# Expert weight loads ordered by the experts that received tokens: turn, place and load tables for the four-place weight ring

A Trainium2 kernel in raw Bass, reviewed for correctness before it was run.

## The reference

~~~python
import numpy as np
import jax
import jax.numpy as jnp
def _softmax(x, axis=-1):
    return jax.nn.softmax(x, axis=axis)
def _gelu(x):
    return jax.nn.gelu(x, approximate=True)
def _silu(x):
    return jax.nn.silu(x)
def _sigmoid(x):
    return jax.nn.sigmoid(x)
def _layernorm(x, axis=-1, eps=1e-05):
    m = jnp.mean(x, axis=axis, keepdims=True)
    v = jnp.var(x, axis=axis, keepdims=True)
    return (x - m) / jnp.sqrt(v + eps)
def _scatter_add(tgt, idx, src, axis=0):
    return tgt.at[idx].add(src)
def _segment_sum(src, seg, n):
    return jax.ops.segment_sum(src, seg, n)
kernel_name = 'mk_cond_resid_d2_seqx_r2_4a87ed'
def setup_inputs(seed: int=0):
    np.random.seed(seed)
    _w = jnp.asarray
    def _rec_inputs():
        import jax
        import jax.numpy as jnp
        _rk = jax.random.key(seed)
        x = -0.000125 + 0.9999 * jax.random.normal(jax.random.fold_in(_rk, 1), (4, 1024, 512), jnp.float32)
        _lenS = 1024 - jax.random.randint(jax.random.fold_in(_rk, 7), (4,), 0, max(1, 1024 // 4) + 1, jnp.int32)
        _lenS2 = 1024 - jax.random.randint(jax.random.fold_in(_rk, 8), (4,), 0, max(1, 1024 // 4) + 1, jnp.int32)
        cond_1024 = 0.00513981 + 1.0024 * jax.random.normal(jax.random.fold_in(_rk, 11), (4, 512), jnp.float32)
        return (x, cond_1024)
    x, cond_1024 = _rec_inputs()
    def _L0_cond_setup():
        import jax, jax.numpy as jnp
        import numpy as np
        IN_FEATURES = 512
        OUT_FEATURES = 512
        BATCH = 32
        SEQ = 512
        EPS = 1e-08
        key = jax.random.key(seed)
        k1, k2, k3 = jax.random.split(key, 3)
        Efou = jax.random.normal(k1, (BATCH, SEQ, IN_FEATURES), dtype=jnp.float32)
        y = jax.random.normal(k2, (BATCH, IN_FEATURES), dtype=jnp.float32)
        weight = jax.random.normal(k3, (IN_FEATURES, OUT_FEATURES), dtype=jnp.float32)
        return {'Efou': Efou, 'y': y, 'weight': weight}
    _L0_cond_all = _L0_cond_setup()
    _L0_cond_in = {k: v for k, v in _L0_cond_all.items() if k in ('weight',)}
    del _L0_cond_all
    def _L1_cond_setup():
        import jax, jax.numpy as jnp
        import numpy as np
        D, HS, HE, E, K = (512, 1024, 512, 8, 2)
        B, T = (4, 512)
        N_SHARED = 1
        key = jax.random.key(seed)
        ks = jax.random.split(key, 9)
        g = lambda k, shape, s: jax.random.normal(k, shape, jnp.float32) * s
        return {'x': g(ks[0], (B, T, D), 1.0), 't_emb': g(ks[1], (B, D), 1.0), 'router_W': g(ks[2], (2 * D, E), 0.01), 'router_bias': jnp.zeros((E,), jnp.float32), 'w1': g(ks[3], (D, HS), 0.02), 'w3': g(ks[4], (D, HS), 0.02), 'w2': g(ks[5], (HS, D), 0.02), 'W1e': g(ks[6], (E, D, HE), 0.02), 'W2e': g(ks[7], (E, HE, D), 0.02)}
    _L1_cond_all = _L1_cond_setup()
    _L1_cond_in = {k: v for k, v in _L1_cond_all.items() if k in ('router_W', 'router_bias', 'w1', 'w3', 'w2', 'W1e', 'W2e')}
    del _L1_cond_all
    return {'x': x, 'cond_1024': cond_1024, 'L0_cond_weight': _L0_cond_in['weight'], 'L1_cond_router_W': _L1_cond_in['router_W'], 'L1_cond_router_bias': _L1_cond_in['router_bias'], 'L1_cond_w1': _L1_cond_in['w1'], 'L1_cond_w3': _L1_cond_in['w3'], 'L1_cond_w2': _L1_cond_in['w2'], 'L1_cond_W1e': _L1_cond_in['W1e'], 'L1_cond_W2e': _L1_cond_in['W2e']}
def reference(x, cond_1024, L0_cond_weight, L1_cond_router_W, L1_cond_router_bias, L1_cond_w1, L1_cond_w3, L1_cond_w2, L1_cond_W1e, L1_cond_W2e):
    import jax
    import jax.numpy as jnp
    def _L0_cond_ref(Efou, y, weight):
        import jax, jax.numpy as jnp
        import numpy as np
        IN_FEATURES = 512
        OUT_FEATURES = 512
        BATCH = 32
        SEQ = 512
        EPS = 1e-08
        scale = 1.0 / np.sqrt(np.float32(weight.shape[0]))
        ys = y * scale
        d = jax.lax.rsqrt(jnp.einsum('bi,io->bo', ys * ys, weight * weight) + EPS)
        out = jnp.einsum('bsi,io->bso', Efou * ys[:, None, :], weight) * d[:, None, :]
        return out
    def _L1_cond_ref(x, t_emb, router_W, router_bias, w1, w3, w2, W1e, W2e):
        import jax, jax.numpy as jnp
        import numpy as np
        D, HS, HE, E, K = (512, 1024, 512, 8, 2)
        B, T = (4, 512)
        N_SHARED = 1
        Bb, Tt, C = x.shape
        xf = x.reshape(-1, C)
        tf = jnp.broadcast_to(t_emb[:, None, :], (Bb, Tt, C)).reshape(-1, C)
        N = xf.shape[0]
        shared = jax.nn.silu(xf @ w1) * (xf @ w3) @ w2
        s = jax.nn.sigmoid((jnp.concatenate([xf, tf], axis=-1) @ router_W).astype(jnp.float32))
        sel_scores = s + router_bias
        _, topk_idx = jax.lax.top_k(sel_scores, K)
        s_sel = jnp.take_along_axis(s, topk_idx, axis=1)
        denom = s_sel.sum(axis=1, keepdims=True)
        gates = jnp.where(denom > 1e-09, s_sel / (denom + 1e-09), 1.0 / K).astype(x.dtype)
        combine = jnp.zeros((N, E), x.dtype).at[jnp.arange(N)[:, None], topk_idx].add(gates)
        h = jax.nn.gelu(jnp.einsum('nc,ech->enh', xf, W1e), approximate=False)
        y = jnp.einsum('enh,ehc->enc', h, W2e)
        routed = jnp.einsum('ne,enc->nc', combine, y)
        return ((shared + routed) / (N_SHARED + K)).reshape(Bb, Tt, C)
    x = x + _L0_cond_ref(x, cond_1024, L0_cond_weight)
    x = x + _L1_cond_ref(x, cond_1024, L1_cond_router_W, L1_cond_router_bias, L1_cond_w1, L1_cond_w3, L1_cond_w2, L1_cond_W1e, L1_cond_W2e)
    return x
_drawn_inputs = setup_inputs
def setup_inputs(seed=0):
    import zlib
    import numpy as np
    out = dict(_drawn_inputs(seed))
    spreads = {'L1_cond_router_bias': (0.0, 0.769)}
    factors = {'L1_cond_router_W': 19.985}
    for name, (base, spread) in spreads.items():
        noise = np.random.default_rng([zlib.crc32(name.encode()), seed]).standard_normal(out[name].shape)
        drawn = base * np.exp(spread * noise) if base else spread * noise
        out[name] = jnp.asarray(drawn.astype(out[name].dtype))
    for name, factor in factors.items():
        out[name] = (out[name] * factor).astype(out[name].dtype)
    return out
~~~

## The kernel before

This version passed the check below.

Parts that the change does not touch are left out, as marked.

~~~python
import numpy as np
import concourse.bass as bass
from concourse import mybir
from concourse.alu_op_type import AluOpType as ALU
from contextlib import ExitStack
FP32 = mybir.dt.float32
FP32R = mybir.dt.float32r
INT32 = mybir.dt.int32
ACT = mybir.ActivationFunctionType
AX = mybir.AxisListType
P = 128
BATCH, SEQ, D = 4, 1024, 512
TOK = BATCH * SEQ
DC = D // P
HS = 1024
HC = HS // P
HE = 512
E = 8
K = 2
BLK = 512
NBLK = TOK // BLK
SUB = BLK // P
NT = TOK // P
RING = 4
TILES = -(-(K * TOK // P + E - 1) // RING) * RING
PAIR = 2
SLOTS = TILES * P
PADROWS = P
EPS = 1e-8
THIRD = 1.0 / 3.0
PIECE = 1024
HALF = DC * D
EP = E * 2 * HALF // PIECE
WRING = 4
HRING = 2 * WRING
EBLK = 2
KIB = 1024
C_ID, C_TRI, C_ONE, C_THR, C_REV, C_TIX, C_END = 0, 128, 256, 384, 416, 424, 424 + TILES
def shared_moe_kernel(nc, xT, w0, condT, router_w, router_b, shared_w, expert_w, consts, tokid, padslots, padrows, out):
    ctx = ExitStack()
    with ctx:
# ... lines 42 to 44 left out
        def sem(name):
            return ctx.enter_context(nc.semaphore(name))
# ... lines 47 to 79 left out
        at = [200.0]
        def small(name, shape, dt=FP32):
            n = 1
            for s in shape:
# ... lines 84 to 86 left out
            assert base + at[0] * KIB <= nc.sbuf_usable_end
            return t
        cst = small("cst", [C_END])
        ident, tri, ones = cst[:, C_ID:C_ID + P], cst[:, C_TRI:C_TRI + P], cst[:, C_ONE:C_ONE + P]
        rw = small("rw", [2 * DC, E])
        rb = small("rb", [E])
        cnd = small("cnd", [DC, BATCH])
        mod = small("mod", [DC, BATCH])
        modsq = small("modsq", [DC, BATCH])
        dvar = small("dvar", [DC, BATCH])
        dtmp = small("dtmp", [DC, BATCH])
        dsc = small("dsc", [DC, BATCH])
        rconst = small("rconst", [BATCH, E])
        score = small("score", [NT, E])
        tid = small("tid", [NT], INT32)
        rec = small("rec", [K, NT, 2], INT32)
        sadr = small("sadr", [K, NT], INT32)
        slot = small("slot", [TILES, 2], INT32)
        etab = small("etab", [TILES], INT32)
        eplace = small("eplace", [TILES], INT32)
        ends = small("ends", [E], INT32)
        e8 = small("e8", [6, E])
        s32 = small("s32", [8, NT])
        six = [small(f"six{k}", [1], INT32) for k in range(RING)]
        bank = [ctx.enter_context(nc.psum_tensor(f"bank{i}", [P, 512], FP32)) for i in range(8)]
        lin_ps, tok_ps, misc_ps, logit_ps = bank[0:2], bank[2:4], bank[6], bank[7]
        a_ps, b_ps, o_ps = bank[0:2], bank[2:4], bank[4:8]
        rank_ps = bank[0]
        xt_ps, h_ps, ht_ps, y_ps = bank[0:2], bank[2:4], bank[4:6], bank[6:8]
        x1t_d = nc.dram_tensor("x1t_d", [NBLK, P, DC, BLK], FP32)
        x1_d = nc.dram_tensor("x1_d", [TOK + PADROWS, D], FP32)
        xs_d = nc.dram_tensor("xs_d", [SLOTS, D], FP32)
        we_d = nc.dram_tensor("we_d", [EP, P, 2, PIECE], FP32R)
        slots_d = nc.dram_tensor("slots_d", [SLOTS, 2], INT32)
        small_in = sem("small_in")
        cond_in, w0_in = sem("cond_in"), sem("w0_in")
        pads_in = sem("pads_in")
        xin_in = [sem(f"xin_in{j}") for j in range(2)]
        wraw_in = [sem(f"wraw_in{j}") for j in range(2)]
        xh_ready, xl_ready = sem("xh_ready"), sem("xl_ready")
        wmh_ready, wml_ready = sem("wmh_ready"), sem("wml_ready")
        prep = sem("prep")
        misc_done = sem("misc_done")
        root = sem("root")
        lin_done = sem("lin_done")
        x1t_done = sem("x1t_done")
        tok_done = sem("tok_done")
        x1_done = sem("x1_done")
        x1t_out = [sem(f"x1t_out{j}") for j in range(2)]
        x1_out = [sem(f"x1_out{j}") for j in range(2)]
        w_high, w_split = sem("w_high"), sem("w_split")
        logit_done, score_done = sem("logit_done"), sem("score_done")
        ab_done, sil_done = sem("ab_done"), sem("sil_done")
        gm_done = sem("gm_done")
        gh_ready, gl_ready = sem("gh_ready"), sem("gl_ready")
        down_done, o_done = sem("down_done"), sem("o_done")
        xres_in, out_stored = sem("xres_in"), sem("out_stored")
        step = sem("step")
        mask_done, rank_mm, rank_done = sem("mask_done"), sem("rank_mm"), sem("rank_done")
        sadr_done, listed, slots_in, etab_done = sem("sadr_done"), sem("listed"), sem("slots_in"), sem("etab_done")
        er_in = [sem(f"er_in{j}") for j in range(2)]
        eh_ready, el_ready = sem("eh_ready"), sem("el_ready")
        ehl_out = [sem(f"ehl_out{j}") for j in range(2)]
        we_in = [sem(f"we_in{i}") for i in range(HRING)]
        weights_in = sem("weights_in")
        rows_in = [sem(f"rows_in{j}") for j in range(2)]
        staged = [sem(f"staged{j}") for j in range(2)]
        issue = sem("issue")
        ixc = sem("ixc")
        xg_in = [sem(f"xg_in{j}") for j in range(2)]
        tx_done, th_done, mm1_done, mm2_done = sem("tx_done"), sem("th_done"), sem("mm1_done"), sem("mm2_done")
        xgth_done, hidth_done = sem("xgth_done"), sem("hidth_done")
        xgt_done, hid_done, hidt_done = sem("xgt_done"), sem("hid_done"), sem("hidt_done")
        ys_done = sem("ys_done")
        added = sem("added")
        block = ctx.enter_context(nc.Block())
        @block.sync
        def _(sp):
# ... lines 165 to 171 left out
            sp.dma_start(xin[:, 0], xT[0]).then_inc(xin_in[0], 16)
            sp.dma_start(cst[:, :], consts).then_inc(small_in, 16)
            sp.dma_start(rb[:, :], router_b).then_inc(small_in, 16)
            sp.dma_start(tid[:, :], tokid).then_inc(small_in, 16)
# ... lines 176 to 181 left out
            def swap_x(n, j, source):
                sp.wait_ge(x1t_done, 4 * n + 4 + 2)
                sp.dma_start(x1t_d[bass.ds(n, 1)].rearrange("a p c t -> p (a c) t"), x1t[:, j]).then_inc(x1t_out[j], 16)
                sp.wait_ge(xh_ready, 4 * n + 4)
                sp.dma_start(xin[:, j], source).then_inc(xin_in[j], 16)
            with sp.Fori(0, NBLK // 2 - 1) as h:
                for j in range(2):
                    n = 2 * h + j
                    swap_x(n, j, xT[bass.ds(n + 2, 1)].rearrange("a p c t -> p (a c) t"))
                    sp.wait_ge(w_split, n + 1)
                    sp.dma_start(wraw[:, j, :], shared_w[bass.ds(n + 2, 1)].rearrange("a p n -> p (a n)")).then_inc(wraw_in[j], 16)
            for j in range(2):
                n = NBLK - 2 + j
# ... lines 195 to 206 left out
            def load_res(n):
                sp.wait_ge(o_done, 4 * n)
                sp.dma_start(xres[:, :, :], x1_d[bass.ds(n * BLK, BLK), :].rearrange("(s p) d -> p s d", p=P)).then_inc(xres_in, 16)
            def store_out(n):
                sp.wait_ge(o_done, 4 * n + 4)
                sp.dma_start(out[bass.ds(n * BLK, BLK), :].rearrange("(s p) d -> p s d", p=P), outst[:, :, :]).then_inc(out_stored, 16)
            def load_x1t(n, j):
                sp.wait_ge(xh_ready, 4 * (NBLK + n + 1))
                sp.wait_ge(xl_ready, 4 * (NBLK + n + 1))
                sp.dma_start(xin[:, j], x1t_d[bass.ds(n + 2, 1)].rearrange("a p c t -> p (a c) t")).then_inc(xin_in[j], 16)
            load_x1t(0, 0)
            load_res(0)
# ... lines 219 to 221 left out
            def move_piece(n, hc, more=True):
                q = HC * (n - EBLK) + hc
                j = hc % 2
                if more:
                    sp.wait_ge(ehl_out[1 - j], 16 * (HC // 2 * (n - EBLK) + (hc + 1) // 2) + 16)
                    sp.dma_start(eraw[:, 1 - j, 1], expert_w[bass.ds(q + 1, 1)].rearrange("a p n -> p (a n)")).then_inc(er_in[1 - j], 16)
                sp.wait_ge(el_ready, q + 1)
                sp.dma_start(we_d[bass.ds(q, 1)].rearrange("a p s n -> p (a s) n").bitcast(FP32),
                             ehl[:, j].bitcast(FP32)).then_inc(ehl_out[j], 16)
            def middle_block(n, j, last=False):
                for hc in range(HC):
                    move_piece(n, hc, not (last and hc == HC - 1))
                    if hc == 1:
                        store_out(n - 1)
                        load_res(n)
                    if hc == 5:
                        load_x1t(n, j)
            with sp.Fori(EBLK // 2, NBLK // 2 - 2) as h:
                for j in range(2):
                    middle_block(2 * h + j, j)
            middle_block(NBLK - 4, 0)
            middle_block(NBLK - 3, 1, True)
            def load_weight(i):
                sp.dma_start(we[:, i // 2 % WRING, i % 2].rearrange("p h s c n -> p h s (c n)").bitcast(FP32),
                             we_d[2 * i:2 * i + 2].rearrange("h p s n -> p h s n").bitcast(FP32)).then_inc(we_in[i % HRING], 16)
            def weight_loaded(i):
                sp.wait_ge(we_in[i % HRING], 16 * (i // HRING) + 16)
                sp.sem_inc(weights_in, 1)
            for j in range(2):
                sp.wait_ge(ehl_out[j], 16 * EP // 2 + 16)
            load_weight(0)
            for n in (NBLK - 2, NBLK - 1):
                store_out(n - 1)
                load_res(n)
            weight_loaded(0)
            sp.wait_ge(ab_done, HC * NBLK)
            for i in range(1, 5):
                load_weight(i)
            store_out(NBLK - 1)
            for i in range(5, HRING):
                load_weight(i)
            for i in range(1, HRING):
                weight_loaded(i)
            for e in range(WRING, E):
                sp.wait_ge(mm2_done, sp.value_load(ends[0:1, e - WRING:e - WRING + 1], min_val=0, max_val=TILES) + 1)
                load_weight(2 * e)
                load_weight(2 * e + 1)
                weight_loaded(2 * e)
                weight_loaded(2 * e + 1)
            sp.wait_ge(pads_in, 48)
            sp.wait_ge(out_stored, 16 * NBLK)
            sp.wait_ge(added, 16 * TILES)
        @block.tensor
        def _(pe):
            pe.sem_inc(lin_done, 1)
            pe.sem_inc(tok_done, 5)
            pe.sem_inc(mm2_done, 1)
            pe.wait_ge(prep, 4)
            pe.wait_ge(small_in, 64)
            for o in range(DC):
                for c in range(DC):
                    pe.matmul(misc_ps[:, o * BATCH:(o + 1) * BATCH], w0sq[:, c, o * P:(o + 1) * P], modsq[:, c, :],
                              start=(c == 0), stop=(c == DC - 1))
            for b in range(BATCH):
                for c in range(DC):
                    last = pe.matmul(misc_ps[:, 16 + b * E:16 + (b + 1) * E], condb[:, c, b, :], rw[:, DC + c, :],
                                     start=(c == 0), stop=(c == DC - 1))
            last.then_inc(misc_done, 1)
            def linear(n, wb, j):
                for o in range(DC):
                    pe.wait_ge(x1t_done, 4 * n + o + 1)
                    for c in range(DC):
# ... lines 294 to 298 left out
                        last = pe.matmul(lin_ps[o % 2][:, :], w_lo, xh[:, j, c, :], start=False, stop=(c == DC - 1))
                    last.then_inc(lin_done, 1)
            def by_token(n, j):
                pe.wait_ge(x1t_done, 4 * n + DC + 2)
                for s in range(SUB):
# ... lines 304 to 307 left out
                    for o in range(DC):
                        last = pe.transpose(tok_ps[s % 2][:, o * P:(o + 1) * P], x1t[:, j, o, s * P:(s + 1) * P], ident)
                    last.then_inc(tok_done, 1)
            with pe.Fori(0, NBLK // 4) as i:
                for k in range(4):
# ... lines 313 to 318 left out
            def up(n, hc, j):
# ... lines 320 to 323 left out
                for ps, m in ((a_ps, 0), (b_ps, 1)):
                    for c in range(DC):
# ... lines 326 to 328 left out
                        last = pe.matmul(ps[hc % 2][:, :], w_lo, xh[:, j, c, :], start=False, stop=(c == DC - 1))
                last.then_inc(ab_done, 1)
            def down(n, hc):
                q = HC * n + hc
# ... lines 333 to 336 left out
                for s in range(SUB):
# ... lines 338 to 340 left out
                    last = pe.matmul(o_ps[s][:, :], g_lo, w2h[:, hc, :], start=False, stop=(hc == HC - 1))
                last.then_inc(down_done, 1)
            def shared_block(n, j):
                for hc in range(HC):
# ... lines 345 to 358 left out
            for hc in range(HC):
# ... lines 360 to 364 left out
                if hc == 5:
                    pe.wait_ge(mask_done, 1)
                    pe.wait_ge(gm_done, HC + hc - 1 + 1 + 2)
                    pe.matmul(rank_ps[:, 0:NT * E], tri, rt[:, 4, :], start=True, stop=True)
                    pe.matmul(rank_ps[:, NT * E:2 * NT * E], ones, rt[:, 4, :], start=True, stop=True).then_inc(rank_mm, 1)
                    pe.wait_ge(rank_done, 1)
            with pe.Fori(1, NBLK // 2) as h:
                for j in range(2):
                    shared_block(2 * h + j, j)
            def transpose_x(t, k, turn):
                if k % PAIR == 0:
                    pe.wait_ge(xg_in[k // PAIR % 2], 16 * turn + 16)
                pe.wait_ge(xgt_done, t + 1)
                for c in range(DC):
                    last = pe.transpose(xt_ps[k % 2][:, c * P:(c + 1) * P], xg[:, k % RING, c * P:(c + 1) * P], ident)
                last.then_inc(tx_done, 1)
            def transpose_h(t, k):
                pe.wait_ge(hid_done, t + 1 + 2)
                pe.wait_ge(hidt_done, t + 1)
                for c in range(DC):
                    last = pe.transpose(ht_ps[k % 2][:, c * P:(c + 1) * P], hid[:, k % 2, c * P:(c + 1) * P], ident)
                last.then_inc(th_done, 1)
            def product(ps, high, low, place, m):
                for c in range(DC):
                    w_hi, w_lo = (we[:, bass.ds(place, 1), m, c // 2, part, c % 2, :].rearrange("p a n -> p (a n)") for part in range(2))
                    pe.matmul(ps, high[:, c, :], w_hi, start=(c == 0), stop=False)
                    pe.matmul(ps, high[:, c, :], w_lo, start=False, stop=False)
                    last = pe.matmul(ps, low[:, c, :], w_hi, start=False, stop=(c == DC - 1))
                return last
            def expert_of(t):
                return (pe.value_load(etab[0:1, bass.ds(t, 1)], min_val=0, max_val=E - 1),
                        pe.value_load(eplace[0:1, bass.ds(t, 1)], min_val=0, max_val=WRING - 1))
            def matmul1(t, k):
                e, place = expert_of(t)
                pe.wait_ge(weights_in, 2 * e + 1)
                pe.wait_ge(xgt_done, t + 1 + 2)
                pe.wait_ge(hid_done, t + 1)
                product(h_ps[k % 2][:, :], xgth[:, k % 2], xgtl[:, k % 2], place, 0).then_inc(mm1_done, 1)
            def matmul2(t, k):
                e, place = expert_of(t)
                pe.wait_ge(weights_in, 2 * e + 2)
                pe.wait_ge(hidt_done, t + 1 + 2)
                pe.wait_ge(ys_done, t + 1)
                product(y_ps[k % 2][:, :], hidth[:, k % 2], hidtl[:, k % 2], place, 1).then_inc(mm2_done, 1)
            pe.wait_ge(etab_done, 3)
            pe.wait_ge(gm_done, HC * NBLK - 1 + 2)
            transpose_x(0, 0, 0)
            down(NBLK - 1, HC - 1)
            pe.wait_ge(gm_done, HC * NBLK + 2)
            matmul1(0, 0)
            transpose_x(1, 1, 0)
            pe.wait_ge(o_done, SUB * NBLK)
            transpose_h(0, 0)
            with pe.Fori(0, TILES // RING - 1) as i:
                for k in range(1, RING + 1):
                    t = RING * i + k
                    matmul1(t, k)
                    transpose_x(t + 1, k + 1, i + (k + 1) // RING)
                    matmul2(t - 1, k - 1)
                    transpose_h(t, k)
            for t in range(TILES - RING + 1, TILES):
                matmul1(t, t)
                if t + 1 < TILES:
# ... lines 428 to 432 left out
        def _(act):
# ... lines 434 to 439 left out
            def weight_high(b, wb, i):
                act.wait_ge(lin_done, 4 * DC * i + 1)
                for c in range(DC):
                    act.activation(wmh[:, wb, c, :], w0s[:, c, :], ACT.Copy,
                                   scale=mod[:, c, bass.ds(b, 1)]).then_inc(wmh_ready, 1)
            def by_token(n, turn, j):
                act.wait_ge(x1_out[j], 16 * turn + 16)
                for s in range(SUB):
                    act.wait_ge(tok_done, 4 * n + s + 1 + 5)
                    act.activation(x1tok[:, j, s, :], tok_ps[s % 2][:, :], ACT.Copy).then_inc(x1_done, 1)
                act.wait_ge(x1_done, SUB * n + SUB + 2)
                act.dma_start(x1_d[bass.ds(n * BLK, BLK), :].rearrange("(s p) d -> p s d", p=P), x1tok[:, j]).then_inc(x1_out[j], 16)
            act.wait_ge(xin_in[0], 16)
            for c in range(DC):
# ... lines 454 to 481 left out
            def hidden_high(n, hc):
                act.wait_ge(gm_done, HC * n + hc + 1 + 2)
                act.activation(gh[:, hc % 2, :], gm[:, hc % 2, :], ACT.Copy).then_inc(gh_ready, 1)
            def next_high(n, hc, j, turn):
                if hc == 2:
                    act.wait_ge(xin_in[(j + 1) % 2], 16 * turn + 16)
                    act.wait_ge(ab_done, HC * n)
                if 2 <= hc < 2 + DC:
                    x_high((j + 1) % 2, hc - 2)
            def block_steps(n, j, turn):
                for hc in range(HC):
                    gate(n, hc)
# ... lines 494 to 502 left out
            block_steps(1, 1, NBLK // 2 + 1)
            def middle_steps(n, j, turn):
                for hc in range(HC):
                    gate(n, hc)
# ... lines 507 to 513 left out
            block_steps(NBLK - 2, 0, NBLK - 1)
            def load_rows(t, k, turn):
                j = k // PAIR % 2
                act.wait_ge(staged[j], 16 * turn + 16)
                act.dma_start(xg[:, k % RING:k % RING + PAIR, :],
                              xs_d[bass.ds(t * P, PAIR * P), :].rearrange("(t p) d -> p t d", p=P)).then_inc(xg_in[j], 16)
            act.wait_ge(xl_ready, DC * 2 * NBLK)
            load_rows(0, 0, 0)
            load_rows(PAIR, PAIR, 0)
            block_steps(NBLK - 1, 1, None)
            def take_x(t, k):
                act.wait_ge(tx_done, t + 1)
                act.activation(xgth[:, k % 2].rearrange("p c n -> p (c n)"), xt_ps[k % 2][:, :], ACT.Copy).then_inc(xgth_done, 1)
            def experts_step(t, k, turn, more=True, rows=True):
                act.wait_ge(mm1_done, t + 1)
                act.activation(hid[:, k % 2, :], h_ps[k % 2][:, :], ACT.Gelu).then_inc(hid_done, 1)
# ... lines 530 to 542 left out
        def _(dve):
# ... lines 544 to 553 left out
            dve.wait_ge(cond_in, 16)
            dve.tensor_scalar(mod[:, :, :], cnd[:, :, :], float(np.float32(1.0) / np.sqrt(np.float32(D))), None, ALU.mult).then_inc(prep, 1)
            dve.tensor_copy(condb[:, :, :, :], cnd[:, :, :].unsqueeze(3).to_broadcast([P, DC, BATCH, P])).then_inc(prep, 1)
            dve.wait_ge(prep, 2)
            dve.tensor_tensor(modsq[:, :, :], mod[:, :, :], mod[:, :, :], ALU.mult).then_inc(prep, 1)
            dve.wait_ge(w0_in, 16)
            dve.tensor_tensor(w0sq[:, :, :], w0s[:, :, :], w0s[:, :, :], ALU.mult).then_inc(prep, 1)
            dve.wait_ge(misc_done, 1)
            dve.tensor_scalar(dvar[:, :, :].rearrange("p c b -> p (c b)"), misc_ps[:, 0:DC * BATCH], EPS, None,
                              ALU.add).then_inc(prep, 1)
            dve.tensor_copy(rconst[:, :, :].rearrange("p b e -> p (b e)"), misc_ps[:, 16:16 + BATCH * E])
            dve.wait_ge(root, 1)
# ... lines 566 to 570 left out
            def x_low(m, j, c):
                dve.wait_ge(xh_ready, DC * m + c + 1)
                dve.tensor_tensor(xl[:, j, c, :], xin[:, j, c, :], xh[:, j, c, :].bitcast(FP32), ALU.subtract).then_inc(xl_ready, 1)
            def weight_low(b, wb):
                for c in range(DC):
                    dve.wait_ge(wmh_ready, DC * b + c + 1)
                    dve.scalar_tensor_tensor(wml[:, wb, c, :], w0s[:, c, :], mod[:, c, bass.ds(b, 1)],
                                             wmh[:, wb, c, :].bitcast(FP32), ALU.mult, ALU.subtract).then_inc(wml_ready, 1)
            for c in range(DC):
                x_low(0, 0, c)
            with dve.Fori(0, NBLK // 4) as i:
                weight_low(2 * i, 0)
                for k in range(4):
                    n, j = 4 * i + k, k % 2
                    for o in range(DC):
# ... lines 586 to 589 left out
                        dve.scalar_tensor_tensor(x1t[:, j, o, :], lin_ps[o % 2][:, :], dsc[:, o, bass.ds(2 * i + k // 2, 1)],
                                                 xin[:, j, o, :], ALU.mult, ALU.add).then_inc(x1t_done, 1)
                        x_low(n + 1, (k + 1) % 2, o)
                    if k == 0:
# ... lines 594 to 596 left out
                    dve.tensor_tensor(w13l[:, bass.ds(n, 1)].rearrange("p a m c n -> p (a m c n)"), wraw[:, j, :],
                                      w_hi, ALU.subtract).then_inc(w_split, 1)
            def w2_low(g):
                dve.wait_ge(w_high, HC + g + 1)
                dve.tensor_tensor(w2l[:, 2 * g:2 * g + 2, :].rearrange("p b n -> p (b n)"), wraw[:, g % 2, :],
                                  w2h[:, 2 * g:2 * g + 2, :].rearrange("p b n -> p (b n)").bitcast(FP32),
                                  ALU.subtract).then_inc(w_split, 1)
            w2_low(0)
            dve.wait_ge(tok_done, 4 * NBLK + 5)
            dve.tensor_tensor(score[:, :, :].rearrange("p (b t) e -> p b t e", b=BATCH),
                              logit_ps[:, 0:NT * E].rearrange("p (b t e) -> p b t e", b=BATCH, e=E),
                              rconst[:, :, :].unsqueeze(2).to_broadcast([P, BATCH, NT // BATCH, E]), ALU.add).then_inc(logit_done, 1)
            def product(n, hc):
                dve.wait_ge(sil_done, HC * n + hc + 1)
                dve.tensor_tensor(gm[:, hc % 2, :], sil[:, hc % 2, :], b_ps[hc % 2][:, :], ALU.mult).then_inc(gm_done, 1)
            def hidden_low(n, hc):
                dve.wait_ge(gh_ready, HC * n + hc + 1)
                dve.tensor_tensor(gl[:, hc % 2, :], gm[:, hc % 2, :], gh[:, hc % 2, :].bitcast(FP32), ALU.subtract).then_inc(gl_ready, 1)
            def output(n):
                dve.wait_ge(down_done, HC * (n + 1))
                dve.wait_ge(xres_in, 16 * (n + 1))
                dve.wait_ge(out_stored, 16 * n)
                for s in range(SUB):
                    dve.scalar_tensor_tensor(outst[:, s, :], o_ps[s][:, :], THIRD, xres[:, s, :], ALU.mult, ALU.add).then_inc(o_done, 1)
            def block_step(n, hc, j, more):
                product(n, hc)
                if more and 2 <= hc < 2 + DC:
                    x_low(NBLK + n + 1, (j + 1) % 2, hc - 2)
                hidden_low(n, hc)
            def row(r, shape=(NT, E), dt=None):
                v = rt[:, r, :] if dt is None else rt[:, r, :].bitcast(dt)
                return v.rearrange("p (a b) -> p a b", b=shape[1])
# ... lines 629 to 632 left out
            SEL, KEY, CHOICE, MASK = 0, 1, (2, 3), 4
# ... lines 634 to 656 left out
            WITHIN, TOTAL, PING, PONG, POS = 0, 1, 5, 6, 7
# ... lines 658 to 663 left out
            def first_slots():
                count = row(PING)[:, NT - 1, :]
                then(dve.tensor_tensor(row(PONG, (E, NT)), count.unsqueeze(2).to_broadcast([P, E, NT]),
                                       cst[:, C_THR:C_THR + NT].unsqueeze(1).to_broadcast([P, E, NT]), ALU.is_gt))
                then(dve.tensor_reduce(e8[:, 0, :], row(PONG, (E, NT)), AX.X, ALU.add))
                src = 0
                for d, dst in ((1, 1), (2, 2), (4, 1)):
                    dve.tensor_copy(e8[:, dst, 0:d], e8[:, src, 0:d])
                    then(dve.tensor_tensor(e8[:, dst, d:E], e8[:, src, d:E], e8[:, src, 0:E - d], ALU.add))
                    src = dst
                then(dve.tensor_tensor(e8[:, 3, :], e8[:, 1, :], e8[:, 0, :], ALU.subtract))
                then(dve.tensor_scalar(e8[:, 4, :], e8[:, 3, :], float(P), None, ALU.mult))
                then(dve.tensor_tensor(row(POS), row(PING), row(TOTAL), ALU.subtract))
                then(dve.tensor_tensor(row(POS), row(POS), row(WITHIN), ALU.add))
                then(dve.tensor_tensor(row(POS), row(POS), per_expert(e8[:, 4, :]), ALU.add))
            def slot_rows():
                for k in range(K):
                    pos = s32[:, 3, :].bitcast(INT32)
                    tile_, part = s32[:, 4, :].bitcast(INT32), s32[:, 5, :].bitcast(INT32)
                    then(dve.tensor_tensor(row(PONG), row(CHOICE[k]), row(POS), ALU.mult))
                    then(dve.tensor_reduce(s32[:, 0, :], row(PONG), AX.X, ALU.add))
                    then(dve.tensor_copy(pos, s32[:, 0, :]))
                    then(dve.tensor_single_scalar(tile_, pos, 7, ALU.logical_shift_right))
                    then(dve.tensor_single_scalar(part, pos, P - 1, ALU.bitwise_and))
                    dve.scalar_tensor_tensor(sadr[:, k, :], part, float(TILES), tile_, ALU.mult, ALU.add).then_inc(sadr_done, 1)
            def expert_table():
                cmp_ = rt[0:1, PING:PING + 3, :].rearrange("p a b -> p (a b)")[:, 0:TILES * E].rearrange("p (t e) -> p t e", e=E)
                then(dve.tensor_tensor(cmp_, e8[0:1, 1, :].unsqueeze(1).to_broadcast([1, TILES, E]),
                                       cst[0:1, C_TIX:C_TIX + TILES].unsqueeze(2).to_broadcast([1, TILES, E]), ALU.is_le))
                etf = rt[0:1, WITHIN, 0:TILES]
                then(dve.tensor_reduce(etf, cmp_, AX.X, ALU.add))
                then(dve.tensor_scalar(etf, etf, float(E - 1), None, ALU.min))
                dve.tensor_copy(etab[0:1, :], etf).then_inc(etab_done, 1)
                place = rt[0:1, TOTAL, 0:TILES]
                then(dve.tensor_scalar(place, etf, float(WRING), float(-WRING), ALU.is_ge, ALU.mult))
                dve.tensor_tensor(eplace[0:1, :], place, etf, ALU.add).then_inc(etab_done, 1)
                dve.tensor_copy(ends[:, :], e8[:, 1, :]).then_inc(etab_done, 1)
            for hc in range(HC):
                block_step(0, hc, 0, True)
                if hc in (0, 2, 4):
                    w2_low(1 + hc // 2)
                if hc == 5:
                    dve.wait_ge(score_done, 1)
                    then(dve.tensor_tensor(row(SEL), score[:, :, :], per_expert(rb[:, :]), ALU.add))
                if hc == 6:
                    choose(0)
                if hc == 7:
                    choose(1)
            for hc in range(HC):
                block_step(1, hc, 1, True)
                if hc == 0:
                    output(0)
                if hc == 1:
                    dve.tensor_tensor(row(MASK), row(CHOICE[0]), row(CHOICE[1]), ALU.add).then_inc(mask_done, 1)
                    gates()
                if hc == 5:
                    dve.wait_ge(rank_mm, 1)
                    then(dve.tensor_copy(rt[:, WITHIN:TOTAL + 1, :].rearrange("p a b -> p (a b)"), rank_ps[:, :]))
                    dve.sem_inc(rank_done, 1)
                    scan_tiles()
                if hc == 6:
                    first_slots()
                if hc == 7:
                    slot_rows()
                    expert_table()
            def piece_low(n, hc):
                dve.wait_ge(eh_ready, HC * (n - EBLK) + hc + 1)
                dve.tensor_tensor(ehl[:, hc % 2, 1], eraw[:, hc % 2, 1], ehl[:, hc % 2, 0].bitcast(FP32), ALU.subtract).then_inc(el_ready, 1)
            with dve.Fori(1, NBLK // 2 - 1) as h:
                for j in range(2):
                    for hc in range(HC):
                        block_step(2 * h + j, hc, j, True)
                        if hc == 0:
                            output(2 * h + j - 1)
                        piece_low(2 * h + j, hc)
            for n in (NBLK - 2, NBLK - 1):
                for hc in range(HC):
                    block_step(n, hc, n % 2, n < NBLK - 1)
                    if hc == 0:
                        output(n - 1)
            output(NBLK - 1)
            def take_x(t, k):
                dve.wait_ge(xgth_done, t + 1)
                dve.tensor_tensor(xgtl[:, k % 2].rearrange("p c n -> p (c n)"), xt_ps[k % 2][:, :],
                                  xgth[:, k % 2].rearrange("p c n -> p (c n)").bitcast(FP32), ALU.subtract).then_inc(xgt_done, 1)
            def take_h(t, k):
                dve.wait_ge(hidth_done, t + 1)
                dve.tensor_tensor(hidtl[:, k % 2].rearrange("p c n -> p (c n)"), ht_ps[k % 2][:, :],
                                  hidth[:, k % 2].rearrange("p c n -> p (c n)").bitcast(FP32), ALU.subtract).then_inc(hidt_done, 1)
            def take_y(t, k, reused=True):
                dve.wait_ge(mm2_done, t + 1 + 1)
                if reused:
                    dve.wait_ge(added, 16 * (t + 1 - RING))
                dve.tensor_scalar(ys[:, k % RING, :], y_ps[k % 2][:, :], slot[:, bass.ds(t, 1), 1].bitcast(FP32), None,
                                  ALU.mult).then_inc(ys_done, 1)
            dve.wait_ge(slots_in, 16)
            take_x(0, 0)
            take_x(1, 1)
# ... lines 762 to 771 left out
                    take_h(t, k)
            for t in range(TILES - RING + 1, TILES):
                if t + 1 < TILES:
                    take_x(t + 1, t + 1)
                take_y(t - 1, t - 1)
                take_h(t, t)
            take_y(TILES - 1, TILES - 1)
        @block.gpsimd
        def _(pool):
            IO = bass.IndirectOffsetOnAxis
            pool.wait_ge(pads_in, 48)
            for k in range(K):
                pool.wait_ge(sadr_done, k + 1)
                for i in range(NT):
                    pool.indirect_dma_start(slots_d[:, :], IO(sadr[:, k, i:i + 1], 0), rec[:, k, i, :], None).then_inc(listed, 16)
            pool.wait_ge(listed, 16 * K * NT)
            pool.dma_start(slot[:, :, :], slots_d[:, :].rearrange("(p t) c -> p t c", p=P)).then_inc(slots_in, 16)
            pool.wait_ge(slots_in, 16)
            pool.wait_ge(etab_done, 3)
            for j in range(2):
                pool.wait_ge(x1_out[j], 16 * NBLK // 2 + 16)
            def store_rows(g):
                pool.wait_ge(rows_in[g % 2], 16 * PAIR * (g // 2 + 1))
                pool.dma_start(xs_d[g * PAIR * P:(g + 1) * PAIR * P, :].rearrange("(t p) d -> p t d", p=P),
                               xs[:, g % 2]).then_inc(staged[g % 2], 16)
            for g in range(TILES // PAIR):
                if g >= 2:
                    pool.wait_ge(staged[g % 2], 16 * (g // 2))
                for k in range(PAIR):
                    t = g * PAIR + k
                    pool.indirect_dma_start(xs[:, g % 2, k, :], None, x1_d[:, :], IO(slot[:, t, 0:1], 0)).then_inc(rows_in[g % 2], 16)
                if g:
                    store_rows(g - 1)
            store_rows(TILES // PAIR - 1)
            def scatter(t, k, copies):
                if not isinstance(t, int) or t:
                    pool.wait_ge(added, 16 * t)
                pool.tensor_copy(six[k][:, :], slot[:, bass.ds(t, 1), 0]).then_inc(ixc, 1)
                pool.wait_ge(ys_done, t + 1 + 2)
                pool.wait_ge(ixc, copies)
                pool.sem_inc(issue, 1)
                pool.indirect_dma_start(out[:, :], IO(six[k][:, :], 0), ys[:, k, :], None,
                                        compute_op=ALU.add).then_inc(added, 16)
            pool.wait_ge(out_stored, 16 * NBLK)
            for t in range(RING):
                scatter(t, t, t + 1)
# ... lines 818 to 835 left out
def kernel(**inputs):
# ... lines 837 to 859 left out
    args = {n: nc.dram_tensor(n, v.shape, mybir.dt.from_np(v.dtype), kind="ExternalInput").ap() for n, v in arrays.items()}
    out = nc.dram_tensor("out", (TOK + PADROWS, D), FP32, kind="ExternalOutput").ap()
# ... lines 862 to 865 left out
~~~

## The change

The routed phase loads each expert's two weight matrices into a ring of four places. Instead of loading experts 0 to 7 in fixed order, the Vector engine now ranks the experts that own at least one tile, gives each a turn, and puts the unused ones behind them. It writes a load table for the sync engine (expert, ring place and the tile count that must be finished first) and two tile tables for the tensor engine (turn and place). The tensor engine then waits for the weights by turn, so experts without tokens no longer sit in front of those that have work.

~~~diff
--- before.py
+++ after.py
@@ -101,11 +101,12 @@
         tid = small("tid", [NT], INT32)
         rec = small("rec", [K, NT, 2], INT32)
         sadr = small("sadr", [K, NT], INT32)
         slot = small("slot", [TILES, 2], INT32)
-        etab = small("etab", [TILES], INT32)
-        eplace = small("eplace", [TILES], INT32)
-        ends = small("ends", [E], INT32)
+        turn_of = small("turn_of", [TILES], INT32)
+        place_of = small("place_of", [TILES], INT32)
+        loads = small("loads", [3, E], INT32)
+        o8 = small("o8", [8, E])
         e8 = small("e8", [6, E])
         s32 = small("s32", [8, NT])
         six = [small(f"six{k}", [1], INT32) for k in range(RING)]
         bank = [ctx.enter_context(nc.psum_tensor(f"bank{i}", [P, 512], FP32)) for i in range(8)]
@@ -142,9 +143,9 @@
         down_done, o_done = sem("down_done"), sem("o_done")
         xres_in, out_stored = sem("xres_in"), sem("out_stored")
         step = sem("step")
         mask_done, rank_mm, rank_done = sem("mask_done"), sem("rank_mm"), sem("rank_done")
-        sadr_done, listed, slots_in, etab_done = sem("sadr_done"), sem("listed"), sem("slots_in"), sem("etab_done")
+        sadr_done, listed, slots_in, tables_done = sem("sadr_done"), sem("listed"), sem("slots_in"), sem("tables_done")
         er_in = [sem(f"er_in{j}") for j in range(2)]
         eh_ready, el_ready = sem("eh_ready"), sem("el_ready")
         ehl_out = [sem(f"ehl_out{j}") for j in range(2)]
         we_in = [sem(f"we_in{i}") for i in range(HRING)]
@@ -240,35 +241,40 @@
                 for j in range(2):
                     middle_block(2 * h + j, j)
             middle_block(NBLK - 4, 0)
             middle_block(NBLK - 3, 1, True)
-            def load_weight(i):
-                sp.dma_start(we[:, i // 2 % WRING, i % 2].rearrange("p h s c n -> p h s (c n)").bitcast(FP32),
-                             we_d[2 * i:2 * i + 2].rearrange("h p s n -> p h s n").bitcast(FP32)).then_inc(we_in[i % HRING], 16)
+            def table(row_, r, most):
+                return sp.value_load(loads[0:1, row_, r:r + 1], min_val=0, max_val=most)
+            def load_weight(i, e, place):
+                sp.dma_start(we[:, place, i % 2].rearrange("p a h s c n -> p (a h) (s c n)").bitcast(FP32),
+                             we_d[bass.ds(e * 4 + i % 2 * 2, 2)].rearrange("h p s n -> p h (s n)").bitcast(FP32)).then_inc(we_in[i % HRING], 16)
             def weight_loaded(i):
                 sp.wait_ge(we_in[i % HRING], 16 * (i // HRING) + 16)
                 sp.sem_inc(weights_in, 1)
+            sp.wait_ge(tables_done, 3)
+            first = [table(0, r, E - 1) for r in range(WRING)]
             for j in range(2):
                 sp.wait_ge(ehl_out[j], 16 * EP // 2 + 16)
-            load_weight(0)
+            load_weight(0, first[0], slice(0, 1))
             for n in (NBLK - 2, NBLK - 1):
                 store_out(n - 1)
                 load_res(n)
             weight_loaded(0)
             sp.wait_ge(ab_done, HC * NBLK)
             for i in range(1, 5):
-                load_weight(i)
+                load_weight(i, first[i // 2], slice(i // 2, i // 2 + 1))
             store_out(NBLK - 1)
             for i in range(5, HRING):
-                load_weight(i)
+                load_weight(i, first[i // 2], slice(i // 2, i // 2 + 1))
             for i in range(1, HRING):
                 weight_loaded(i)
-            for e in range(WRING, E):
-                sp.wait_ge(mm2_done, sp.value_load(ends[0:1, e - WRING:e - WRING + 1], min_val=0, max_val=TILES) + 1)
-                load_weight(2 * e)
-                load_weight(2 * e + 1)
-                weight_loaded(2 * e)
-                weight_loaded(2 * e + 1)
+            for r in range(WRING, E):
+                e, place, over = table(0, r, E - 1), table(1, r, WRING - 1), table(2, r, TILES)
+                sp.wait_ge(mm2_done, over + 1)
+                for i in (2 * r, 2 * r + 1):
+                    load_weight(i, e, bass.ds(place, 1))
+                for i in (2 * r, 2 * r + 1):
+                    weight_loaded(i)
             sp.wait_ge(pads_in, 48)
             sp.wait_ge(out_stored, 16 * NBLK)
             sp.wait_ge(added, 16 * TILES)
         @block.tensor
@@ -391,23 +397,23 @@
                     pe.matmul(ps, high[:, c, :], w_lo, start=False, stop=False)
                     last = pe.matmul(ps, low[:, c, :], w_hi, start=False, stop=(c == DC - 1))
                 return last
             def expert_of(t):
-                return (pe.value_load(etab[0:1, bass.ds(t, 1)], min_val=0, max_val=E - 1),
-                        pe.value_load(eplace[0:1, bass.ds(t, 1)], min_val=0, max_val=WRING - 1))
+                return (pe.value_load(turn_of[0:1, bass.ds(t, 1)], min_val=0, max_val=E - 1),
+                        pe.value_load(place_of[0:1, bass.ds(t, 1)], min_val=0, max_val=WRING - 1))
             def matmul1(t, k):
-                e, place = expert_of(t)
-                pe.wait_ge(weights_in, 2 * e + 1)
+                turn, place = expert_of(t)
+                pe.wait_ge(weights_in, 2 * turn + 1)
                 pe.wait_ge(xgt_done, t + 1 + 2)
                 pe.wait_ge(hid_done, t + 1)
                 product(h_ps[k % 2][:, :], xgth[:, k % 2], xgtl[:, k % 2], place, 0).then_inc(mm1_done, 1)
             def matmul2(t, k):
-                e, place = expert_of(t)
-                pe.wait_ge(weights_in, 2 * e + 2)
+                turn, place = expert_of(t)
+                pe.wait_ge(weights_in, 2 * turn + 2)
                 pe.wait_ge(hidt_done, t + 1 + 2)
                 pe.wait_ge(ys_done, t + 1)
                 product(y_ps[k % 2][:, :], hidth[:, k % 2], hidtl[:, k % 2], place, 1).then_inc(mm2_done, 1)
-            pe.wait_ge(etab_done, 3)
+            pe.wait_ge(tables_done, 3)
             pe.wait_ge(gm_done, HC * NBLK - 1 + 2)
             transpose_x(0, 0, 0)
             down(NBLK - 1, HC - 1)
             pe.wait_ge(gm_done, HC * NBLK + 2)
@@ -685,20 +691,50 @@
                     then(dve.tensor_copy(pos, s32[:, 0, :]))
                     then(dve.tensor_single_scalar(tile_, pos, 7, ALU.logical_shift_right))
                     then(dve.tensor_single_scalar(part, pos, P - 1, ALU.bitwise_and))
                     dve.scalar_tensor_tensor(sadr[:, k, :], part, float(TILES), tile_, ALU.mult, ALU.add).then_inc(sadr_done, 1)
-            def expert_table():
+            def turns():
+                some, upto, place, last, turn = (o8[:, r, :] for r in (0, 1, 2, 3, 4))
+                index = cst[:, C_TIX:C_TIX + E]
+                then(dve.tensor_scalar(some, e8[:, 0, :], 0.5, None, ALU.is_gt))
+                src = 0
+                for d, dst in ((1, 2), (2, 3), (4, 1)):
+                    dve.tensor_copy(o8[:, dst, 0:d], o8[:, src, 0:d])
+                    then(dve.tensor_tensor(o8[:, dst, d:E], o8[:, src, d:E], o8[:, src, 0:E - d], ALU.add))
+                    src = dst
+                used = o8[:, 1, E - 1:E]
+                then(dve.tensor_tensor(turn, index, upto, ALU.subtract))
+                then(dve.tensor_scalar(turn, turn, used, None, ALU.add))
+                then(dve.scalar_tensor_tensor(last, upto, -1.0, turn, ALU.add, ALU.subtract))
+                then(dve.tensor_tensor(last, last, some, ALU.mult))
+                then(dve.tensor_tensor(turn, turn, last, ALU.add))
+                then(dve.tensor_scalar(last, index, used, None, ALU.min))
+                then(dve.tensor_scalar(place, last, float(WRING), float(-WRING), ALU.is_ge, ALU.mult))
+                then(dve.tensor_tensor(place, place, last, ALU.add))
+                dve.tensor_copy(loads[:, 1, :], place)
+                match = rt[:, PING, 0:E * E].rearrange("p (a b) -> p a b", b=E)
+                def pick(row_, wanted, values):
+                    then(dve.tensor_tensor(match, turn.unsqueeze(1).to_broadcast([P, E, E]),
+                                           wanted.unsqueeze(2).to_broadcast([P, E, E]), ALU.is_equal))
+                    then(dve.tensor_tensor(match, match, values.unsqueeze(1).to_broadcast([P, E, E]), ALU.mult))
+                    then(dve.tensor_reduce(o8[:, 5, :], match, AX.X, ALU.add))
+                    return dve.tensor_copy(loads[:, row_, :], o8[:, 5, :])
+                then(pick(0, last, index))
+                then(dve.tensor_scalar(last, last, float(-WRING), None, ALU.add))
+                pick(2, last, e8[:, 1, :]).then_inc(tables_done, 1)
+            def tile_tables():
+                then(dve.tensor_scalar(o8[:, 7, :], o8[:, 0, :], -2.0 * TILES, 2.0 * TILES, ALU.mult, ALU.add))
+                then(dve.tensor_tensor(o8[:, 7, :], o8[:, 7, :], e8[:, 1, :], ALU.add))
+                then(dve.tensor_scalar(o8[:, 6, :], o8[:, 1, :], -1.0, None, ALU.add))
                 cmp_ = rt[0:1, PING:PING + 3, :].rearrange("p a b -> p (a b)")[:, 0:TILES * E].rearrange("p (t e) -> p t e", e=E)
-                then(dve.tensor_tensor(cmp_, e8[0:1, 1, :].unsqueeze(1).to_broadcast([1, TILES, E]),
+                then(dve.tensor_tensor(cmp_, o8[0:1, 7, :].unsqueeze(1).to_broadcast([1, TILES, E]),
                                        cst[0:1, C_TIX:C_TIX + TILES].unsqueeze(2).to_broadcast([1, TILES, E]), ALU.is_le))
-                etf = rt[0:1, WITHIN, 0:TILES]
-                then(dve.tensor_reduce(etf, cmp_, AX.X, ALU.add))
-                then(dve.tensor_scalar(etf, etf, float(E - 1), None, ALU.min))
-                dve.tensor_copy(etab[0:1, :], etf).then_inc(etab_done, 1)
-                place = rt[0:1, TOTAL, 0:TILES]
-                then(dve.tensor_scalar(place, etf, float(WRING), float(-WRING), ALU.is_ge, ALU.mult))
-                dve.tensor_tensor(eplace[0:1, :], place, etf, ALU.add).then_inc(etab_done, 1)
-                dve.tensor_copy(ends[:, :], e8[:, 1, :]).then_inc(etab_done, 1)
+                turn, place = rt[0:1, WITHIN, 0:TILES], rt[0:1, TOTAL, 0:TILES]
+                then(dve.tensor_reduce(turn, cmp_, AX.X, ALU.add))
+                then(dve.tensor_scalar(turn, turn, o8[0:1, 6, E - 1:E], None, ALU.min))
+                dve.tensor_copy(turn_of[0:1, :], turn).then_inc(tables_done, 1)
+                then(dve.tensor_scalar(place, turn, float(WRING), float(-WRING), ALU.is_ge, ALU.mult))
+                dve.tensor_tensor(place_of[0:1, :], place, turn, ALU.add).then_inc(tables_done, 1)
             for hc in range(HC):
                 block_step(0, hc, 0, True)
                 if hc in (0, 2, 4):
                     w2_low(1 + hc // 2)
@@ -724,9 +760,10 @@
                 if hc == 6:
                     first_slots()
                 if hc == 7:
                     slot_rows()
-                    expert_table()
+                    turns()
+                    tile_tables()
             def piece_low(n, hc):
                 dve.wait_ge(eh_ready, HC * (n - EBLK) + hc + 1)
                 dve.tensor_tensor(ehl[:, hc % 2, 1], eraw[:, hc % 2, 1], ehl[:, hc % 2, 0].bitcast(FP32), ALU.subtract).then_inc(el_ready, 1)
             with dve.Fori(1, NBLK // 2 - 1) as h:
@@ -786,9 +823,9 @@
                     pool.indirect_dma_start(slots_d[:, :], IO(sadr[:, k, i:i + 1], 0), rec[:, k, i, :], None).then_inc(listed, 16)
             pool.wait_ge(listed, 16 * K * NT)
             pool.dma_start(slot[:, :, :], slots_d[:, :].rearrange("(p t) c -> p t c", p=P)).then_inc(slots_in, 16)
             pool.wait_ge(slots_in, 16)
-            pool.wait_ge(etab_done, 3)
+            pool.wait_ge(tables_done, 3)
             for j in range(2):
                 pool.wait_ge(x1_out[j], 16 * NBLK // 2 + 16)
             def store_rows(g):
                 pool.wait_ge(rows_in[g % 2], 16 * PAIR * (g // 2 + 1))
~~~

## The check

The check is the build for the chip, then a run in the instruction-level simulator with its race detector on. The run must end, and the outputs must be finite and agree with the reference within bounds. The ways it can end:

A. it passes
B. a data race: two accesses to the same memory (SBUF, PSUM or DRAM) that nothing orders, a PSUM bank conflict among them
C. a semaphore race: a wait that different increments can meet, or an increment or clear that is not ordered with a wait and can change what the wait sees
D. deadlock or hang: instructions wait on each other for ever, whether the build finds the cycle, the simulator stops, or the run times out
E. NaN or inf turns up in an output or on the way
F. wrong values: finite, but they differ from the reference by more than the check allows
G. a read of memory that was never written or still holds another tile's data, or an access out of bounds
H. the build refuses the kernel: no space, an operand or instruction that the hardware rules do not allow, or a check of the builder such as low-precision accumulation
I. the chip stops the program with an error

## The review, before the run

**Turn arithmetic.** `some` marks experts with tiles. The three-step scan goes through `o8` rows 2, 3, 1 and leaves the inclusive count in `upto`, with row 0 intact. For an unused expert, `turn = index - upto + used`. For a used one, the masked correction `(upto - 1 - turn) * some` gives `upto - 1`. This is a permutation of 0..7.

**Load table.** `last = min(r, used)`, so each `r >= used` names the first unused expert. With `used = 8`, `last` never exceeds 7. Every wanted turn matches exactly one expert, so row 0 stays in 0..7. Row 1 is `last`, less 4 when `last >= 4`, so it stays in 0..3. Row 2 matches `last - 4`; a negative value matches nothing and gives 0, and the initial `pe.sem_inc(mm2_done, 1)` meets that wait.

**Ring reuse.**
- `used = 8`: turn 4 goes to place 0 after turn 0's end.
- `used = 5`: r = 5, 6, 7 all load into place 1 after turn 1's end. Turn 5 does not exist, so nobody reads that place again.
- `used = 2`: r = 2 and 3 fill their static places, and r = 4..7 reload place 2, which no tile uses.
- Repeated writes to one place are ordered, because both `weight_loaded(i)` waits precede the next loads.
- `mm2_done >= over + 1` means tiles 0..over-1 are finished. Their earlier `matmul1` reads on the same engine are then finished too.

**Tile tables.** `o8[7]` is the end for used experts and at least 144 for unused ones, so `is_le` against t in 0..71 counts only used experts. Padding tiles clamp to `used - 1`. `place_of` applies the same formula as the load table. `cmp_` needs 576 of the 768 elements in rows 5 to 7.

**Deadlock.** Each used turn has at least one tile, and turn order follows tile order. The load of turn r waits for turn r-4. Its last tile is at least four before turn r's first, so `matmul1(t)` running ahead of `matmul2(t-1)` cannot block it. Surplus loads come after all useful ones.

**Counts.** `tables_done` gets three increments, all from DVE in order. SP, PE and Pool each wait for 3. `weights_in` rises once per half load, in turn order. `we_in` reaches 16 and then 32, as `16 * (i // HRING) + 16` expects.

**Ordering on DVE.** Dependent operations pass through `then`, including the `pick(0, ...)` copy before `o8[5]` is rewritten. The copy into `loads[:, 1, :]` has no increment of its own, but later increments on DVE follow it. The existing scan in `first_slots` relies on the same pattern. `match` reuses row PING, last read in `first_slots`. Row WITHIN is also dead by then.

**DRAM source.** `e * 4 + i % 2 * 2` equals the old `2 * i` when the expert equals the turn, and the slice ends at 32 = EP at most. Loading any expert first needs every piece. The two waits `16 * EP // 2 + 16` cover all 32 and still precede the first load.

**Destination.** The first eight loads keep their static places, so aliasing with earlier phases is unchanged. Both sides are [128, 2, 2048] with contiguous rows, and `(s c n)` matches `(s n)`.

**Space.** The small tensors grow from 7232 to 7552 bytes with their padding, or about 207.4 KiB from the 200 KiB start. The SBUF page of the Trainium skill gives about 208 KiB usable.

**Uninitialised reads and numerics.** `index` now reads C_TIX on all partitions, while only row 0 was used before. The DMA from `consts` fills `cst` on all partitions; only partition 0 of `loads` reaches a register, so the values in its other rows cannot change which weights are loaded. All table values are small exact integers. The matrix arithmetic is untouched.

**Least trusted place.** `load_weight` with `bass.ds(place, 1)` is the only visible plain DMA whose SBUF destination is held in a register. Its source is register-held as well. The form has three dimensions, like the existing dynamic DMAs, and range bounds are given. The unseen base in the space assertion is the other small doubt.

Chances: A 87%, B 3%, C 1%, D 2%, E 0.5%, F 2%, G 0.5%, H 3.5%, I 0.5%.

Forecast: A.

## The result

The version passed the check.

## An earlier try

An earlier version of this change failed with a data race:

~~~text
RaceCondition: Single-core race (core 0)
WRITE(o8_98) without proper synchronization with prior op READ(o8_98) which is DVE instruction #244, but this WRITE is only synchronized with DVE instructions through #243.
Prior Instruction I-5525 : DVE TensorCopy wait:S[step]>=81 out=[dt.int32@loads_97_set+16:[[24, 128], [1, 8]]] in=[dt.float32@o8_98_set+40:[[64, 128], [1, 8]]]  update:S[tables_done]++1
Current Instruction I-5526 : DVE TensorScalarPtr out=[dt.float32@o8_98_set+40:[[64, 128], [1, 8]]] in=[dt.float32@o8_98_set:[[64, 128], [1, 8]], -144, 144] op0=AluOpType.mult reverse0=False op1=AluOpType.add reverse1=False apply_transpose=False is_tensor_scalar_addr=False is_scalar_tensor_tensor=False is_tensor_tensor_scan=False negate_second_output=False  update:S[step]++1
~~~

From that version to this one:

~~~diff
--- before.py
+++ after.py
@@ -716,23 +716,23 @@
                     then(dve.tensor_tensor(match, turn.unsqueeze(1).to_broadcast([P, E, E]),
                                            wanted.unsqueeze(2).to_broadcast([P, E, E]), ALU.is_equal))
                     then(dve.tensor_tensor(match, match, values.unsqueeze(1).to_broadcast([P, E, E]), ALU.mult))
                     then(dve.tensor_reduce(o8[:, 5, :], match, AX.X, ALU.add))
                     return dve.tensor_copy(loads[:, row_, :], o8[:, 5, :])
                 then(pick(0, last, index))
                 then(dve.tensor_scalar(last, last, float(-WRING), None, ALU.add))
                 pick(2, last, e8[:, 1, :]).then_inc(tables_done, 1)
             def tile_tables():
-                then(dve.tensor_scalar(o8[:, 5, :], o8[:, 0, :], -2.0 * TILES, 2.0 * TILES, ALU.mult, ALU.add))
-                then(dve.tensor_tensor(o8[:, 5, :], o8[:, 5, :], e8[:, 1, :], ALU.add))
+                then(dve.tensor_scalar(o8[:, 7, :], o8[:, 0, :], -2.0 * TILES, 2.0 * TILES, ALU.mult, ALU.add))
+                then(dve.tensor_tensor(o8[:, 7, :], o8[:, 7, :], e8[:, 1, :], ALU.add))
                 then(dve.tensor_scalar(o8[:, 6, :], o8[:, 1, :], -1.0, None, ALU.add))
                 cmp_ = rt[0:1, PING:PING + 3, :].rearrange("p a b -> p (a b)")[:, 0:TILES * E].rearrange("p (t e) -> p t e", e=E)
-                then(dve.tensor_tensor(cmp_, o8[0:1, 5, :].unsqueeze(1).to_broadcast([1, TILES, E]),
+                then(dve.tensor_tensor(cmp_, o8[0:1, 7, :].unsqueeze(1).to_broadcast([1, TILES, E]),
                                        cst[0:1, C_TIX:C_TIX + TILES].unsqueeze(2).to_broadcast([1, TILES, E]), ALU.is_le))
                 turn, place = rt[0:1, WITHIN, 0:TILES], rt[0:1, TOTAL, 0:TILES]
                 then(dve.tensor_reduce(turn, cmp_, AX.X, ALU.add))
                 then(dve.tensor_scalar(turn, turn, o8[0:1, 6, E - 1:E], None, ALU.min))
                 dve.tensor_copy(turn_of[0:1, :], turn).then_inc(tables_done, 1)
                 then(dve.tensor_scalar(place, turn, float(WRING), float(-WRING), ALU.is_ge, ALU.mult))
                 dve.tensor_tensor(place_of[0:1, :], place, turn, ALU.add).then_inc(tables_done, 1)
             for hc in range(HC):
                 block_step(0, hc, 0, True)
~~~

## Why

**What decides it: row 5 of `o8`.** The earlier try differs only in `tile_tables`, which put the per-expert ends in row 5 instead of row 7. The last step of `turns` is `pick(2, last, e8[:, 1, :]).then_inc(tables_done, 1)`. Its closing copy reads `o8[:, 5, :]` and raises `tables_done`, not `step`.

In the earlier try the very next DVE instruction wrote row 5. In the message, the copy is DVE instruction #244 and reads `o8_98_set+40`, which is 5 × 8 elements in. The write is "only synchronized with DVE instructions through #243". In code order #243 is the `tensor_reduce` inside `pick`. The `then` around the new write orders what follows that write, not what precedes it.

With row 7, nothing writes row 5 after that copy. No wait was added; the conflict was removed by giving the value its own row. The first operation of `tile_tables` now reads row 0 and writes row 7, which no earlier line uses. By the time its `step` wait has passed, the copy is covered as well.

**Other DVE operations without `then`.** The scan copies `dve.tensor_copy(o8[:, dst, 0:d], o8[:, src, 0:d])` are each followed by a `then` operation. The message counts order as "through" an instruction, so a wait on the later one covers the earlier one. The copy into `loads[:, 1, :]` reads row 2, which is not written again. The copy into `turn_of` reads row WITHIN, and the next write goes to row TOTAL. All three tables are finished before `tables_done` reaches 3.

**Ring places.** `sp.wait_ge(mm2_done, over + 1)` holds turn r until turn r-4 has finished. Used turns are dense and have at least one tile each. The last tile of turn r-4 is therefore at least four before the first tile of turn r. `matmul1(t)` runs only one tile ahead of `matmul2(t-1)`, so it cannot block the load it needs.

Had empty experts kept turns in the middle, that distance would shrink. With three empty experts between two used ones, `matmul1` of the first tile would wait for a load. That load would wait for a `matmul2` placed later in PE's code. Not run.

**Padding tiles.** The experts' tiles number at most 64 + 7 = 71 and TILES is 72, so tile 71 is always padding. `then(dve.tensor_scalar(turn, turn, o8[0:1, 6, E - 1:E], None, ALU.min))` clamps it to the last used turn. Without the clamp and with eight used experts, its turn would be 8. Unless the `max_val=E - 1` bound of `value_load` stopped the program first, `matmul1` would then wait for 17 in `weights_in`, which only reaches 16. Not run.

**Unused experts.** Their entry in row 7 is at least 144, so `is_le` against tile numbers 0 to 71 never counts them. Surplus loads from turn 4 on all go to one place that no later tile reads (with two used experts, the static load of turn 3 fills a second unread place). The two `weight_loaded` waits keep successive loads to that place apart.

**Not settled.** The runs do not show how many experts received tiles. The branches for fewer than eight used experts rest on reading alone. The body of `then` is among the left-out lines; its effect is inferred from `update:S[step]++1` and `wait:S[step]>=81`.

## On a chip

No chip run is shown, so the weight load whose SBUF place and DRAM row are both held in registers is untested there; the code gives only value ranges. The Vector engine page of the Trainium skill reports stale same-engine reads when no semaphore stands between a write and the next read. It gives no measurement for the write-after-read order that the detector rejected in the earlier try.

## The review in hindsight

The forecast was right. The steps that carried it were the dense turns, the distance of four tiles and the walk through several values of `used`. They answer the hang and ring-reuse questions by reading, and the pass agrees with them for the inputs that were run.

One step holds for this version but was too loose: "Dependent operations pass through `then`, including the `pick(0, ...)` copy before `o8[5]` is rewritten." The copy at the end of `pick(2, ...)` does not pass through `then`; it raises only `tables_done`. The review does not say whether any instruction writes row 5 after that copy. The answer, that `tile_tables` uses rows 7 and 6, is what separates this version from the earlier try that raced.

The same sentence could have been written about that earlier version, and there it would have hidden the fault. Listing, for each DVE operation without `then`, the rows it reads and the next write to them would have shown the point from the code alone.

The remark that later DVE increments cover the copy into `loads[:, 1, :]` was correct, and the detector's "through #243" supports it.

## What to carry to other kernels

When a helper orders most operations on one engine, list those that skip it or raise another semaphore. For each, find the next write to anything it reads or writes, and the next read of anything it writes: in the earlier try the very next instruction wrote a scratch row that such a copy reads, with nothing to order the two, and that was reported as a race. A wait attached after an instruction does not order that instruction behind the one before it. Giving the new value its own small row can remove the conflict without another wait.
